# A change to a kernel

A Trainium2 kernel in raw Bass. Each change is traced through the code before it is run; then its result is given, and at the end why.

## The inputs

From the reference program:

~~~python
kernel_name = 'mk_adaln_d1_jaxref_r4_ee8f5a'
_drawn_inputs = setup_inputs
def setup_inputs(seed: int=0):
    np.random.seed(seed)
    _w = jnp.asarray
    def _L0_attn_setup():
        import jax, jax.numpy as jnp
        import numpy as np
        DIM = 256
        HEADS = 16
        HEAD_DIM = DIM // HEADS
        SCALE = float(HEAD_DIM ** (-0.25))
        ROPE_BASE = 10000.0
        def apply_rope(x):
            B, N, H, D = x.shape
            half = D // 2
            inv_freq = 1.0 / ROPE_BASE ** (jnp.arange(half, dtype=jnp.float32) / half)
            freqs = jnp.arange(N, dtype=jnp.float32)[:, None] * inv_freq[None, :]
            cos = jnp.cos(freqs)[None, :, None, :].astype(x.dtype)
            sin = jnp.sin(freqs)[None, :, None, :].astype(x.dtype)
            x1, x2 = (x[..., :half], x[..., half:])
            return jnp.concatenate([x1 * cos - x2 * sin, x1 * sin + x2 * cos], axis=-1)
        key = jax.random.key(seed)
        k1, k2, k3 = jax.random.split(key, 3)
        x = jax.random.normal(k1, (4, 1024, DIM), dtype=jnp.float32)
        w_qkv = jax.random.normal(k2, (DIM, 3 * DIM), dtype=jnp.float32) * 0.02
        w_out = jax.random.normal(k3, (DIM, DIM), dtype=jnp.float32) * 0.02
        return {'x': x, 'w_qkv': w_qkv, 'w_out': w_out}
    _L0_attn_in = _L0_attn_setup()
    def _L0_ffn_setup():
        import jax, jax.numpy as jnp
        import numpy as np
        B, S, D, H, E = (2, 512, 256, 1024, 8)
        key = jax.random.key(seed)
        k0, k1, k2, k3 = jax.random.split(key, 4)
        x = jax.random.normal(k0, (B, S, D), dtype=jnp.float32)
        router_w = jax.random.normal(k1, (E, D), dtype=jnp.float32) * 0.02
        w1 = jax.random.normal(k2, (E, D, H), dtype=jnp.float32) * 0.02
        w2 = jax.random.normal(k3, (E, H, D), dtype=jnp.float32) * 0.02
        return {'x': x, 'router_w': router_w, 'w1': w1, 'w2': w2}
    _L0_ffn_in = _L0_ffn_setup()
    _L0_c = _w((lambda *s: np.random.randn(*s).astype(np.float32) * 0.05)(8, 256))
    _L0_wmod = _w((lambda *s: np.random.randn(*s).astype(np.float32) * 0.05)(256, 6 * 256) * 256 ** (-0.5))
    _d = {'L0_attn_x': _L0_attn_in['x'], 'L0_attn_w_qkv': _L0_attn_in['w_qkv'], 'L0_attn_w_out': _L0_attn_in['w_out'], 'L0_ffn_router_w': _L0_ffn_in['router_w'], 'L0_ffn_w1': _L0_ffn_in['w1'], 'L0_ffn_w2': _L0_ffn_in['w2'], 'L0_c': _L0_c, 'L0_wmod': _L0_wmod}
    _x0 = _d['L0_attn_x']
    _d['L0_attn_x'] = jax.random.normal(jax.random.fold_in(jax.random.key(seed), 1), (8, 512, 256), dtype=_x0.dtype)
    del _x0
    return _d
def setup_inputs(seed=0):
    import zlib
    import numpy as np
    out = dict(_drawn_inputs(seed))
    spreads = {}
    factors = {'L0_attn_w_qkv': 8.0,
     'L0_attn_w_out': 8.0,
     'L0_ffn_router_w': 3.299,
     'L0_ffn_w1': 2.946,
     'L0_ffn_w2': 2.867,
     'L0_c': 2.839,
     'L0_wmod': 2.832}
    for name, (base, spread) in spreads.items():
        noise = np.random.default_rng([zlib.crc32(name.encode()), seed]).standard_normal(out[name].shape)
        drawn = base * np.exp(spread * noise) if base else spread * noise
        out[name] = jnp.asarray(drawn.astype(out[name].dtype))
    for name, factor in factors.items():
        out[name] = (out[name] * factor).astype(out[name].dtype)
    return out
~~~

## The kernel

This version passes the check below. Parts that the changes do not touch are left out, as marked.

~~~python
from contextlib import ExitStack
import numpy as np
import concourse.bass as bass
from concourse import mybir
ALU = mybir.AluOpType
ACT = mybir.ActivationFunctionType
AX_X = mybir.AxisListType.X
F32 = mybir.dt.float32
F16 = mybir.dt.float16
BF16 = mybir.dt.bfloat16
I32 = mybir.dt.int32
U32 = mybir.dt.uint32
P = 128
B, S, D = 8, 512, 256
NH, HD = 16, 16
E, H = 8, 1024
KT = D // P
MT = H // P
CPB = S // P
NC = B * CPB
T = B * S
VW = HD + 1
HG = 8
EW = KT * H
PIECE = 2 * EW // CPB
CUT = PIECE // 2
MAXB = (2 * T + E * (P - 1)) // P
UC = 8
TB = -(-MAXB // UC) * UC
LN_EPS = 1e-5
MASKED = -1e30
DEN_MIN = 1e-6
TOP_EPS = 1e-9
GATE_MIN = 0.25
WS = 64.0
Q_SCALE = float(HD ** -0.25)
ORDER_PE = (("aT", 4), ("ear", 3), ("sc1", 3), ("pj", 4), ("hT", 0), ("h2T", 6), ("pv0", 3), ("Tk", 2), ("pv1", 3),
            ("v", 0), ("state", 2), ("Tq", 2), ("lg", 6), ("sc0", 2), ("qk", 0))
ORDER_DVE = (("st", 0), ("st2", 5), ("mv", 0), ("mv2", 5), ("ve", 0), ("stl", 3), ("f", 2), ("nb", 0), ("sl0", 3),
             ("alo", 4), ("rope", 1), ("t1", 4), ("sl1", 3), ("hlo", 0), ("wlo", 2), ("den", 3), ("rec", 3),
             ("vlo", 0), ("at", 3))
ORDER_POOL = (("rs", 0), ("xm", 0), ("h", 0), ("slo", 2), ("R", 1), ("xm2", 5), ("x1", 4), ("h2", 5))
ORDER_ACT = (("exp", 2), ("sh0", 3), ("xn", 0), ("ahi", 4), ("shi", 2), ("sh1", 3), ("xn2", 5), ("hhi", 0),
             ("whi", 1), ("kTs", 2), ("h2Te", 6), ("vhi", 0), ("sth", 2), ("qTs", 2), ("lge", 6))
ORDER_SP = (("ldx", 0), ("ld", 2), ("moda", 2), ("modg", 6), ("modb", 7), ("modgb", 6), ("ro", 6), ("gb", 6), ("so", 5))
NORM2 = 5
BOTH_NORMS = ("ve", "rs", "nb")
LAG_C = 2
NOWHERE = 2 * T
OUT = -3e38
ROUND = 1.5 * 2 ** 23
HALF_DOWN = 0.5 - 0.5 / P
GB = 8
TG = 8
AHEAD = 5
SHARE_AHEAD = 1
class At:
    def __init__(self, b, c, unroll):
        self.unroll, self.b, self.c = unroll, b + c // unroll, c % unroll
        self.n = self.b * unroll + self.c
        self.p = self.c % 2
        self.pairs = self.b * (unroll // 2) + self.c // 2
    def slot(self, count):
        return self.c % count, self.b * (self.unroll // count) + self.c // count
    def back(self, k):
        return At(self.b, self.c - k, self.unroll)
    def inside(self, count):
        return not isinstance(self.n, int) or 0 <= self.n < count
def wait(eng, sem, value, most=None):
    if isinstance(value, int):
        if most is not None:
            value = min(value, most)
        if value <= 0:
            return
    eng.wait_ge(sem, value)
def adaln_block(nc, x, w_qkv, w_out, router_w, w1, w2, c_in, wmod, rope_cos, rope_sin, out):
    ctx = ExitStack()
    with ctx:
        def sb(name, shape, dt=F32):
            return ctx.enter_context(nc.sbuf_tensor(name, shape, dt))
        def sem(name):
            return ctx.enter_context(nc.semaphore(name))
        bank = [ctx.enter_context(nc.psum_tensor(f"bank{i}", [P, 512], F32)) for i in range(3)]
        hidden = [ctx.enter_context(nc.psum_tensor(f"hidden{g}", [P, 2, 512], F32)) for g in range(2)]
        bank += [hidden[g][:, i, :] for g in range(2) for i in range(2)]
        bank.append(ctx.enter_context(nc.psum_tensor("bank7", [P, 512], F32)))
        mod_d = nc.dram_tensor("mod_rows", (B, 6 * D), F32, kind="Internal").ap()
        rows_d = nc.dram_tensor("ffn_rows", (T, 2 * D), F32, kind="Internal").ap()
        rows_v = rows_d.rearrange("(p i) d -> p i d", i=NC)
        share_d = nc.dram_tensor("shares", (T, E), F32, kind="Internal").ap()
        w1s = [[[sb(f"w1{part}_k{k}_{g}", [P, E * CUT], F16) for g in range(2)] for k in range(KT)]
               for part in ("hi", "lo")]
        w2s = [sb(f"w2_{j}", [P, E * 2 * CUT], F16) for j in range(MT // 2)]
        stage = sb("stage", [P, 2, PIECE])
        ident = sb("ident", [P, P])
        ident16 = sb("ident16", [P, P], F16)
        ident_b = sb("ident_b", [P, P], BF16)
        later = sb("later", [P, P], BF16)
        upto = sb("upto", [P, P], F16)
        ones = sb("ones", [P, P], F16)
        minus_half = sb("minus_half", [P, 2])
        cos_t = sb("cos_t", [P, CPB, HD // 2])
        sin_t = sb("sin_t", [P, CPB, 2, HD // 2])
        wqhi = sb("wqhi", [P, KT, 3 * D], F16)
        wqlo = sb("wqlo", [P, KT, 3 * D], F16)
        wohi = sb("wohi", [P, KT, D], F16)
        wolo = sb("wolo", [P, KT, D], F16)
        rw32 = sb("rw32", [P, KT, E])
        am = sb("am", [P, 2, 2, 4 * P])
        am_flat = am[:, :, :, :].rearrange("p g o n -> p (g o n)")
        mod_a = am_flat[:, 0:4 * D]
        mod_g, mod_gb = am_flat[:, 4 * D:6 * D], am_flat[:, 6 * D:8 * D]
        mod_b = sb("mod_b", [P, 4 * D])
        logits = sb("logits", [P, E, NC])
        xt = sb("xt", [P, 2 * CPB * D])
        st = sb("st", [P, 2, 6])
        mv = sb("mv", [P, 2, 2])
        var = sb("var", [P, 2])
        rstd = sb("rstd", [P, 2])
        nb = sb("nb", [P, 2])
        h = sb("h", [P, D])
        hT = sb("hT", [P, 2, 2, D], F16)
        ra = sb("ra", [P, 2 * D])
        rb = sb("rb", [P, 2 * D])
        feat = sb("feat", [P, 2 * D])
        v16 = sb("v16", [P, CPB, 2, NH, VW], F16)
        qst = sb("qst", [P, NH, 4, HD], F16)
        kst = sb("kst", [P, NH, 4, HD], F16)
        qstT = sb("qstT", [P, 8 * P], F16)
        kstT = sb("kstT", [P, 8 * P], F16)
        amhi = sb("amhi", [P, 2, 2, 4 * P], F16)
        amlo = sb("amlo", [P, 2, 2, 4 * P], F16)
        state = sb("state", [P, 2, 2, NH * VW], F16)
        den = sb("den", [P, NH])
        attn = sb("attn", [P, D])
        aT = sb("aT", [P, 2, D], F16)
        x1 = sb("x1", [P, 2, D])
        h2 = sb("h2", [P, 2, D])
        h2T = sb("h2T", [P, D])
        places = sb("places", [P, P], F16)
        blocks = sb("blocks", [P, TB], F16)
        rev = sb("rev", [P, E, NC], F16)
        chunks_before = sb("chunks_before", [P, E // 2, NC + 1], F16)
        row_id = sb("row_id", [P, NC])
        id16 = sb("id16", [P, NC, 2], F16)
        small = feat[:, 0:8 * NC].rearrange("p (k i) -> p k i", k=8)
        slots = ra[:, 0:4 * NC].rearrange("p (u k i) -> p u k i", u=2, k=2)
        in_block, in_place = (ra[:, (4 + u) * NC:(5 + u) * NC].bitcast(F16) for u in range(2))
        w_q = wqlo[:, :, :].rearrange("p k n -> p (k n)").bitcast(F32)
        block_e, sidx, e_row = (w_q[:, i * TB:(i + 1) * TB] for i in range(3))
        index = w_q[:, 3 * TB:5 * TB].bitcast(I32).rearrange("p (j u) -> p j u", u=2)
        block_e, sidx = (t.bitcast(I32) for t in (block_e, sidx))
        share = w_q[:, 5 * TB:5 * TB + GB]
        shares = wqhi[:, :, :].rearrange("p k n -> p (k n)").bitcast(F32)[:, 0:E * NC]
        gi = sb("gi", [P, GB, 2], U32)
        si = sb("si", [P, GB], U32)
        def halves(t):
            return t.rearrange("p (q n) -> p q n", q=2)
        xg = [t[:, q * 2 * D:(q + 1) * 2 * D] for t in (xt, stage[:, :, :].rearrange("p q n -> p (q n)"))
              for q in range(GB // 2)]
        h_low = (feat[:, :], rb[:, :])
        y_low, y_sum = ra[:, 0:D], ra[:, D:2 * D]
        g32 = am[:, :, :, :].rearrange("p g o n -> p g (o n)")
        ghi = halves(amhi[:, :, :, :].rearrange("p g o n -> p (g o n)"))
        glo = halves(amlo[:, :, :, :].rearrange("p g o n -> p (g o n)"))
        x16 = qstT[:, :].rearrange("p (q n) -> p q n", q=2)
        xs = kstT[:, :].rearrange("p (q n) -> p q n", q=2)
        yw = x1
        places_in = (am_flat.bitcast(F16), *(t[:, :, :, :].rearrange("p g o n -> p (g o n)") for t in (amhi, amlo)))
        blocks_in = (xt[:, :].bitcast(F16), rb[:, :].bitcast(F16))
        v_flat = v16[:, :, :, :, :].rearrange("p c i h w -> p (c i h w)")
        places_by_tile = v_flat[:, 0:P * TG].rearrange("p (n t) -> p n t", t=TG)
        blocks_by_tile = v_flat[:, P * TG:(P + TB) * TG].rearrange("p (n t) -> p n t", t=TG)
        def group_of(parts, g, n):
            for part in parts:
                if g < part.shape[1] // (n * TG):
                    return part[:, g * n * TG:(g + 1) * n * TG].rearrange("p (n t) -> p n t", t=TG)
                g -= part.shape[1] // (n * TG)
        def late(t, lo, n, rows=P):
            half = t.shape[1] // 2
            return t[:, half:2 * half].bitcast(F32)[0:rows, lo:lo + n]
        wmod_raw = [[late(w2s[(k * 3 + j) // 4], (k * 3 + j) % 4 * 512, 512) for j in range(3)] for k in range(KT)]
        wq_raw = [late(w2s[1], 1024, 3 * D), late(w2s[2], 0, 3 * D)]
        wo_raw = late(w2s[2], 768, KT * D).rearrange("p (k n) -> p k n", k=KT)
        rw_raw = late(w2s[2], 1280, D, E)
        c_raw = late(w2s[2], 1536, D, B)
        c_exp = late(w2s[2], 1792, KT * B).rearrange("p (k b) -> p k b", k=KT)
        mod_s = (late(w2s[3], 0, 4 * D, B), late(w1s[1][0][0], 0, 2 * D, B))
        batch0 = late(w2s[2], 1824, P, B)
        iota_i = late(w2s[3], 1152, P).bitcast(I32)
        tile_i = late(w2s[3], 1280, NC).bitcast(I32)
        rev_i = late(w2s[3], 1344, E * NC).bitcast(I32)
        cT = late(w2s[3], 1312, KT * B).rearrange("p (k b) -> p k b", k=KT)
        gate_s = late(w1s[1][0][0], 512, 2 * D, B).rearrange("p (q n) -> p q n", q=2)
        gate_a = late(w1s[1][0][1], 0, 2 * D, B).rearrange("p (q n) -> p q n", q=2)
        flat = stage[:, :, :].rearrange("p q n -> p (q n)")
        def by_expert(t):
            return t.rearrange("p (e i) -> p e i", e=E)
        masked, places_e = (by_expert(flat[:, 256 * k:256 * (k + 1)]) for k in range(2))
        halves16 = flat[:, 512:1024].bitcast(F16)
        ranked, first, second, chosen = (by_expert(halves16[:, 256 * k:256 * (k + 1)]) for k in range(4))
        chosen_flat = halves16[:, 768:1024]
        totals = flat[:, 1024:1152].bitcast(F16).rearrange("p (k n) -> p k n", k=2)
        odds = flat[:, 1280:1792].rearrange("p (k n) -> p k n", k=2)
        odds4 = odds.rearrange("p k (u n) -> p k u n", u=2)
        odd_sum = flat[:, 1792:2048].rearrange("p (k n) -> p k n", k=2)
        fits = mod_b[:, 0:E * TB].rearrange("p (e j) -> p e j", e=E)
        def counters(prefix, names):
            return {k: sem(prefix + k) for k in names.split()}
        a_ = counters("a_", "st mv ve rs nb xn xm h hT hhi hlo v vhi vlo qk rope R exp f shi slo Tq qTs Tk kTs"
                            " state sth stl ear sc0 sh0 sl0 sc1 sh1 sl1 pv0 pv1 den rec at aT ahi alo pj"
                            " t1 x1 st2 mv2 xn2 xm2 h2 h2T h2Te lg lge whi wlo")
        s_x = [sem(f"s_x{c}") for c in range(CPB)]
        s_moda = sem("s_moda")
        s_modb = sem("s_modb")
        s_modg = sem("s_modg")
        s_gb = sem("s_gb")
        s_modgb = sem("s_modgb")
        s_w = [sem("s_w0"), sem("s_w1")]
        s_out = [sem("s_out0"), sem("s_out1")]
        s_row = [sem("s_row0"), sem("s_row1")]
        s_ld = {k: sem("s_ld_" + k) for k in ("c", "wmod0", "wmod", "wq", "wo", "rw", "cos", "sin")}
        s_pool = sem("s_pool")
        s_dve = sem("s_dve")
        s_pe = sem("s_pe")
        s_act = sem("s_act")
        s_ms = sem("s_ms")
        b_ = counters("b_", "block tile")
        s_carry = sem("s_carry")
        c_ = counters("c_", "gi xh xl xT xTe hA hB lA lB sA sB gA gB glA glB y yl ys yw")
        s_g = [sem(f"s_g{q}") for q in range(GB)]
        s_h = [sem(f"s_h{q}") for q in range(GB)]
        s_shares = sem("s_shares")
        s_sc = sem("s_sc")
        x_rows = x.rearrange("b s d -> (b s) d")
        out_rows = out.rearrange("b s d -> (b s) d")
        w1_v = w1.rearrange("e (k p) h -> p e k h", p=P)
        w2_v = w2.rearrange("e (m p) d -> p e m d", p=P)
        MOD = {k: i * D for i, k in enumerate(("sa", "ca", "ga", "sb", "cb", "gb"))}
        def x_slot(a):
            return xt[:, bass.ds((a.b % 2) * (CPB * D) + a.c * D, D)]
        def own(t, u):
            return t.rearrange("p (j u w) -> p j u w", u=2, w=VW)[64 * u:64 * u + 64, :, u, :]
        def steps_of(order, works):
            def step(a):
                for name, lag in order:
                    m = a.back(lag)
                    if m.inside(NC + NORM2 if name in BOTH_NORMS else NC):
                        works[name](m)
            return step
        def steps_a(eng, step, order, after=None, when=0):
            for c in range(2 * CPB):
                step(At(0, c, CPB))
                if c == when and after:
                    after()
            with eng.Fori(2, B - 1) as b:
                for c in range(CPB):
                    step(At(b, c, CPB))
            for c in range(CPB + max(lag for _, lag in order)):
                step(At(B - 1, c, CPB))
        def steps_c(eng, step):
            for c in range(UC):
                step(At(0, c, UC))
            with eng.Fori(1, MAXB // UC) as b:
                for c in range(UC):
                    step(At(b, c, UC))
            for c in range(MAXB % UC + LAG_C):
                step(At(MAXB // UC, c, UC))
        class Chain:
            def __init__(self, eng, sem_):
                self.eng, self.sem, self.n = eng, sem_, 0
            def __call__(self, ins):
                self.n += 1
                ins.then_inc(self.sem, 1)
                self.eng.wait_ge(self.sem, self.n)
        def piece(a, part, half):
            if a.c < KT:
                return w1s[part][a.c][half][:, bass.ds(a.b * CUT, CUT)].rearrange("p (m n) -> p m n", m=2)
            return w2s[2 * (a.c - KT) + half][:, bass.ds(a.b * 2 * CUT, 2 * CUT)].rearrange(
                "p (m q n) -> p m q n", m=2, q=2)[:, :, part, :]
        def staged(a, half):
            return stage[:, a.p, half * CUT:(half + 1) * CUT].rearrange("p (m n) -> p m n", m=2)
        lg_ps = bank[1][:, D:D + E]
        def quarters(g):
            return hidden[g][:, :, :].rearrange("p i (m q n) -> p (i m) q n", m=2, q=2)
        def four(t):
            return t.rearrange("p (m n) -> p m n", m=4)
        block = ctx.enter_context(nc.Block())
        marks = {}
        def carry(eng):
            eng.sem_inc(s_carry, 1)
        POOL_CONST = 18
        POOL_TWO, POOL_EROW = 39, 52
        POOL_IDENT = 4
        ACT_EXP, ACT_ROWS, ACT_WQ, ACT_WO, ACT_TILES, ACT_EXP2, ACT_TOTAL = 1, 2, 4, 5, 7, 8, 9
        MOD_BANK = (1, 5, 6)
        PE_C, PE_MOD_A, PE_ROWS, PE_MOD, PE_TOTAL, PE_RANK, PE_TABLE = 1, 2, 3, 4, 5, 6, 7
        @block.vector
        def _(dve):
# ... lines 300 to 313 left out
            def weight_low(raw, hi, lo):
                link(v.scalar_tensor_tensor(out=lo, in0=raw, scalar=WS, in1=hi, op0=ALU.mult, op1=ALU.subtract))
            def rest_of_modulation():
# ... lines 317 to 324 left out
                link(v.tensor_scalar(gate_s, gates, 0.0, -1e30, ALU.is_lt, ALU.mult))
                for q, k in enumerate(("ga", "gb")):
                    o = MOD[k]
                    link(v.scalar_tensor_tensor(out=mod_s[o // (4 * D)][:, o % (4 * D):o % (4 * D) + D],
# ... lines 329 to 335 left out
            def stats(src, k, done):
                v.bn_stats(st[:, k, :], src).then_inc(a_[done], 1)
            def mean_var(m, k, ready, done):
                wait(dve, a_[ready], m.n + 1)
                carry(dve)
                v.bn_aggr(mv[:, k, :], st[:, k, :]).then_inc(a_[done], 1)
            def steadied(m):
                wait(dve, a_["mv"], m.n + 1, NC)
                wait(dve, a_["mv2"], m.n - NORM2 + 1)
                wait(dve, a_["rs"], m.n)
                v.tensor_scalar(var[:, :], mv[:, :, 1], LN_EPS, None, ALU.add).then_inc(a_["ve"], 1)
            def offset(m):
                wait(dve, a_["rs"], m.n + 1)
                wait(dve, a_["xn"], m.n, NC)
                wait(dve, a_["xn2"], m.n - NORM2)
                v.scalar_tensor_tensor(out=nb[:, :], in0=mv[:, :, 0], scalar=-1.0, in1=rstd[:, :],
                                       op0=ALU.mult, op1=ALU.mult).then_inc(a_["nb"], 1)
                if isinstance(m.n, int) and m.n == 0:
                    for k in range(KT):
                        dve.wait_ge(s_act, ACT_ROWS + 1 + k)
                        weight_low(wq_raw[k], wqhi[:, k, :], wqlo[:, k, :])
                    marks["wq"] = link.n
            def first_stats(m):
                wait(dve, s_x[m.c], 16 * (m.b + 1))
                stats(x_slot(m), 0, "st")
            def h_rest(m):
                wait(dve, a_["hhi"], m.n + 1)
                v.tensor_tensor(hT[:, m.p, 1, :], bank[0][:, 0:D], hT[:, m.p, 0, :], ALU.subtract)\
                    .then_inc(a_["hlo"], 1)
                if isinstance(m.n, int) and m.n == 0:
                    dve.wait_ge(s_act, ACT_WO)
                    weight_low(wo_raw, wohi[:, :, :], wolo[:, :, :])
                    marks["wo"] = link.n
            def v_low(m):
                wait(dve, a_["vhi"], m.n + 1)
                v.scalar_tensor_tensor(out=v16[:, m.c, 1, :, 0:HD],
                                       in0=bank[2][:, 0:D].rearrange("p (h d) -> p h d", d=HD), scalar=1.0 / WS,
                                       in1=v16[:, m.c, 0, :, 0:HD], op0=ALU.mult, op1=ALU.subtract)\
                    .then_inc(a_["vlo"], 1)
# ... lines 375 to 389 left out
            def features(m):
                wait(dve, a_["exp"], m.n + 1)
                v.scalar_tensor_tensor(out=feat[:, :], in0=feat[:, :], scalar=1.0, in1=rb[:, :],
                                       op0=ALU.min, op1=ALU.add).then_inc(a_["f"], 1)
            def scores_low(m, g):
                wait(dve, a_[f"sh{g}"], m.n + 1)
                v.scalar_tensor_tensor(out=amlo[:, g, :, :], in0=hidden[1][:, :, :], scalar=0.0,
                                       in1=amhi[:, g, :, :], op0=ALU.max, op1=ALU.subtract)\
                    .then_inc(a_[f"sl{g}"], 1)
            def state_low(m):
                if m.c == CPB - 1:
                    return
                wait(dve, a_["sth"], (CPB - 1) * m.b + m.c + 1)
                for u in range(2):
                    last = v.tensor_tensor(own(state[:, m.p, 1, :], u), own(bank[4][:, 0:NH * VW], u),
                                           own(state[:, m.p, 0, :], u), ALU.subtract)
                last.then_inc(a_["stl"], 1)
            sums = bank[7][:, 0:NH * VW].rearrange("p (h w) -> p h w", w=VW)
            def denominator(m):
                wait(dve, a_["pv1"], m.n + 1)
                wait(dve, a_["at"], m.n)
                v.tensor_scalar(den[:, :], sums[:, :, HD], DEN_MIN, None, ALU.max).then_inc(a_["den"], 1)
            def reciprocal(m):
                wait(dve, a_["den"], m.n + 1)
                v.reciprocal(den[:, :], den[:, :]).then_inc(a_["rec"], 1)
            def quotient(m):
                wait(dve, a_["rec"], m.n + 1)
                wait(dve, a_["aT"], m.n)
                v.tensor_tensor(attn[:, :].rearrange("p (h d) -> p h d", d=HD), sums[:, :, 0:HD],
                                den[:, :].rearrange("p (h u) -> p h u", u=1).broadcast_to([P, NH, HD]),
                                ALU.mult).then_inc(a_["at"], 1)
            def attention_low(m):
                wait(dve, a_["ahi"], m.n + 1)
                v.tensor_tensor(aT[:, 1, :], bank[0][:, D:2 * D], aT[:, 0, :], ALU.subtract).then_inc(a_["alo"], 1)
            def gated(m):
                wait(dve, a_["pj"], m.n + 1)
                wait(dve, s_out[m.p], 16 * m.pairs)
                wait(dve, s_modg, 16 * (m.b + 1))
                carry(dve)
                v.scalar_tensor_tensor(out=x1[:, m.p, :], in0=bank[2][:, D:2 * D], scalar=1.0 / WS,
                                       in1=mod_g[:, bass.ds((m.b % 2) * D, D)], op0=ALU.mult, op1=ALU.mult)\
                    .then_inc(a_["t1"], 1)
            def second_stats(m):
                wait(dve, a_["x1"], m.n + 1)
                stats(x1[:, m.p, :], 1, "st2")
            def weights_low(m):
                wait(dve, a_["whi"], m.n + 1)
                carry(dve)
                for half in range(2):
                    last = v.scalar_tensor_tensor(out=piece(m, 1, half), in0=staged(m, half), scalar=WS,
                                                  in1=piece(m, 0, half), op0=ALU.mult, op1=ALU.subtract)
                last.then_inc(a_["wlo"], 1)
# ... lines 442 to 449 left out
            def over_e(t):
                return t.rearrange("p e i -> p i e")
            def each_e(r):
                return r.rearrange("p (u i) -> p u i", u=1).broadcast_to([P] + ec)
            def each_i(r):
                return r.rearrange("p (e u) -> p e u", u=1).broadcast_to([P] + ec)
# ... lines 456 to 488 left out
            def by_list(t):
                return t.rearrange("p (i k) -> p k i", k=2)
# ... lines 491 to 499 left out
            def spread(t, g, n):
                return t[:, g * TG:(g + 1) * TG].rearrange("p (u t) -> p u t", u=1).broadcast_to([P, n, TG])
            def block_tiles(g):
                v.tensor_tensor(group_of(blocks_in, g, TB), blocks_by_tile, spread(in_block, g, TB), ALU.is_equal)\
                    .then_inc(b_["block"], 1)
# ... lines 505 to 523 left out
            def load_gi(m):
                q, used = m.slot(GB)
                wait(dve, s_g[q], 16 * used)
                wait(dve, s_h[q], 16 * used)
                v.tensor_copy(gi[:, q, :], index[:, bass.ds(m.n, 1), :].rearrange("p j u -> p (j u)"))\
                    .then_inc(c_["gi"], 1)
# ... lines 530 to 537 left out
            G = TB // UC
# ... lines 539 to 551 left out
            def row_low(m):
                wait(dve, c_["xh"], m.n + 1)
                v.tensor_tensor(xs[:, m.p, D:2 * D], xg[m.c % GB][:, 0:D], xs[:, m.p, 0:D], ALU.subtract)\
                    .then_inc(c_["xl"], 1)
# ... lines 556 to 600 left out
            def diagonal(t):
                link(g.affine_select(out=t[:, :], in_=t[:, :], compare_op=ALU.not_equal, fill=1.0, base=0,
                                     pattern=[[-1, P]], channel_multiplier=1))
# ... lines 604 to 639 left out
            def root(m):
                wait(pool, a_["ve"], m.n + 1)
                wait(pool, a_["nb"], m.n)
                wait(pool, a_["xn"], m.n, NC)
                wait(pool, a_["xn2"], m.n - NORM2)
                g.tensor_tensor(rstd[:, :], var[:, :], minus_half[:, :], ALU.pow).then_inc(a_["rs"], 1)
            def modulated(m, dst, rows, part, op, ready, loaded, done):
                wait(pool, a_[ready], m.n + 1)
                if m.c == 0 and loaded is not None:
                    wait(pool, loaded, 16 * (m.b + (loaded is not s_moda)))
                if isinstance(m.n, int) and m.n == 0:
                    pool.wait_ge(s_act, ACT_ROWS)
                carry(pool)
                g.tensor_tensor(dst, dst, rows[:, bass.ds((m.b % 2) * 2 * D + part * D, D)], op).then_inc(a_[done], 1)
            def stack_low(m):
                wait(pool, a_["shi"], m.n + 1)
                f = feat[:, :].rearrange("p (q h u d) -> p q h u d", q=2, h=NH, u=1)
                g.tensor_tensor(qst[:, :, 1:4:2, :], f[:, 0].broadcast_to([P, NH, 2, HD]), qst[:, :, 0:3:2, :],
                                ALU.subtract)
                g.tensor_tensor(kst[:, :, 2:4, :], f[:, 1].broadcast_to([P, NH, 2, HD]), kst[:, :, 0:2, :],
                                ALU.subtract).then_inc(a_["slo"], 1)
            def residual(m):
                wait(pool, a_["t1"], m.n + 1)
                carry(pool)
                g.tensor_tensor(x1[:, m.p, :], x1[:, m.p, :], x_slot(m), ALU.add).then_inc(a_["x1"], 1)
            def rotated(m):
                wait(pool, a_["rope"], m.n + 1)
                g.tensor_tensor(ra[:, :], ra[:, :], rb[:, :], ALU.add).then_inc(a_["R"], 1)
# ... lines 668 to 674 left out
            def each_e(r):
                return r.rearrange("p (u i) -> p u i", u=1).broadcast_to([P, E, NC])
# ... lines 677 to 710 left out
            def gather(m):
                wait(pool, c_["gi"], m.n + 1)
                wait(pool, c_["yw"], m.n - GB + 1)
                carry(pool)
                q = m.c % GB
                g.indirect_dma_start(xg[q], None, rows_d,
                                     bass.IndirectOffsetOnAxis(ap=gi[:, q, 0:1], axis=0)).then_inc(s_g[q], 16)
            def gather_share(m):
                q, used = m.slot(GB)
                wait(pool, c_["gi"], m.n + 1)
                wait(pool, c_["yw"], m.n - GB + 1)
                carry(pool)
                g.indirect_dma_start(share[:, q:q + 1], None, share_rows,
                                     bass.IndirectOffsetOnAxis(ap=gi[:, q, 1:2], axis=0)).then_inc(s_h[q], 16)
# ... lines 725 to 747 left out
            def copy(out_, in_, scale=1.0):
                return v.activation(out_, in_, ACT.Copy, scale=scale)
# ... lines 750 to 757 left out
            def qkv_weights():
                act.wait_ge(s_ld["wq"], 16 * KT)
                for k in range(KT):
                    copy(wqhi[:, k, :], wq_raw[k], WS).then_inc(s_act, 1)
            def output_weights():
                act.wait_ge(s_ld["wo"], 16)
                copy(wohi[:, :, :], wo_raw, WS).then_inc(s_act, 1)
            def normalised(m, k, dst, src, ready, done):
                wait(act, a_["nb"], ready)
                carry(act)
                v.activation(dst, src, ACT.Identity, bias=nb[:, k:k + 1], scale=rstd[:, k:k + 1])\
                    .then_inc(a_[done], 1)
            def first_normalised(m):
                wait(act, a_["hT"], m.n)
                normalised(m, 0, h[:, :], x_slot(m), m.n + 1, "xn")
                if isinstance(m.n, int) and m.n == 0:
                    qkv_weights()
            def second_normalised(m):
                wait(act, a_["h2T"], m.n - 1)
                wait(act, s_row[m.p], 16 * m.pairs)
                normalised(m, 1, h2[:, m.p, :], x1[:, m.p, :], m.n + NORM2 + 1, "xn2")
            def earlier_done(m):
                prev = m.back(1)
                if prev.inside(NC) and prev.c > 0:
                    wait(act, a_["ear"], (CPB - 1) * prev.b + prev.c)
            def h_high(m):
                wait(act, a_["hT"], m.n + 1)
                wait(act, a_["qk"], m.n - 1)
                wait(act, a_["v"], m.n - 1)
                copy(hT[:, m.p, 0, :], bank[0][:, 0:D]).then_inc(a_["hhi"], 1)
                if isinstance(m.n, int) and m.n == 0:
                    output_weights()
            def v_high(m):
                wait(act, a_["v"], m.n + 1)
                wait(act, a_["pv1"], m.n - CPB + 1)
                copy(v16[:, m.c, 0, :, 0:HD], bank[2][:, 0:D].rearrange("p (h d) -> p h d", d=HD), 1.0 / WS)\
                    .then_inc(a_["vhi"], 1)
            def relu_exp(m):
                wait(act, a_["R"], m.n + 1)
                wait(act, a_["slo"], m.n)
                v.activation(rb[:, :], ra[:, :], ACT.Relu)
                v.activation(feat[:, :], ra[:, :], ACT.Exp).then_inc(a_["exp"], 1)
            def stack_high(m):
                wait(act, a_["f"], m.n + 1)
                wait(act, a_["Tq"], m.n)
                wait(act, a_["Tk"], m.n)
                prev = m.back(1)
                if prev.inside(NC) and prev.c < CPB - 1:
                    wait(act, a_["state"], (CPB - 1) * prev.b + prev.c + 1)
                f = feat[:, :].rearrange("p (q h u d) -> p q h u d", q=2, h=NH, u=1)
                copy(qst[:, :, 0:3:2, :], f[:, 0].broadcast_to([P, NH, 2, HD]))
                copy(kst[:, :, 0:2, :], f[:, 1].broadcast_to([P, NH, 2, HD])).then_inc(a_["shi"], 1)
            def q_copy(m):
                wait(act, a_["Tq"], m.n + 1)
                wait(act, a_["sc1"], m.n)
                earlier_done(m)
                copy(qstT[:, :], bank[3][:, :].bitcast(F16)).then_inc(a_["qTs"], 1)
            def k_copy(m):
                wait(act, a_["Tk"], m.n + 1)
                wait(act, a_["sc1"], m.n)
                copy(kstT[:, :], bank[3][:, :].bitcast(F16)).then_inc(a_["kTs"], 1)
            def scores_high(m, g):
                wait(act, a_[f"sc{g}"], m.n + 1)
                wait(act, a_[f"pv{g}"], m.n)
                v.activation(amhi[:, g, :, :], hidden[1][:, :, :], ACT.Relu).then_inc(a_[f"sh{g}"], 1)
            def state_high(m):
                if m.c == CPB - 1:
                    return
                wait(act, a_["state"], (CPB - 1) * m.b + m.c + 1)
                earlier_done(m)
                copy(own(state[:, m.p, 0, :], 0), own(bank[4][:, 0:NH * VW], 0))
                copy(own(state[:, m.p, 0, :], 1), own(bank[4][:, 0:NH * VW], 1)).then_inc(a_["sth"], 1)
            def attention_high(m):
                wait(act, a_["aT"], m.n + 1)
                wait(act, a_["pj"], m.n)
                copy(aT[:, 0, :], bank[0][:, D:2 * D]).then_inc(a_["ahi"], 1)
            def h2_copy(m):
                wait(act, a_["h2T"], m.n + 1)
                wait(act, a_["lg"], m.n)
                copy(h2T[:, :], bank[1][:, 0:D]).then_inc(a_["h2Te"], 1)
            def logits_out(m):
                wait(act, a_["lg"], m.n + 1)
                copy(logits[:, :, bass.ds(m.n, 1)], lg_ps.rearrange("p (e u) -> p e u", u=1)).then_inc(a_["lge"], 1)
            def weights_high(m):
                wait(act, s_w[m.p], 16 * (m.pairs + 1))
                copy(piece(m, 0, 0), staged(m, 0), WS)
                copy(piece(m, 0, 1), staged(m, 1), WS).then_inc(a_["whi"], 1)
# ... lines 845 to 855 left out
            def row_high(m):
                q, used = m.slot(GB)
                wait(act, s_g[q], 16 * (used + 1))
                wait(act, c_["xT"], m.n - 1)
                copy(xs[:, m.p, 0:D], xg[q][:, 0:D]).then_inc(c_["xh"], 1)
# ... lines 861 to 886 left out
            def mm3(dst, xhi_, xlo_, whi, wlo, start=True, stop=True):
                t.matmul(dst, xhi_, whi, start=start, stop=False)
                t.matmul(dst, xhi_, wlo, start=False, stop=False)
                return t.matmul(dst, xlo_, whi, start=False, stop=stop)
# ... lines 891 to 895 left out
            def modulation_of(j):
                for k in range(KT):
                    last = t.matmul(bank[MOD_BANK[j]][0:B, :], cT[:, k, :], wmod_raw[k][j],
                                    start=(k == 0), stop=(k == KT - 1))
                return last
# ... lines 901 to 906 left out
            def rest_of_modulation():
                pe.wait_ge(s_ld["rw"], 16)
                for k in range(KT):
                    t.transpose(bank[7][:, k * E:(k + 1) * E], rw_raw[:, k * P:(k + 1) * P], ident[0:E, 0:E])
                pe.wait_ge(s_ld["wmod"], 16 * KT * 2)
                modulation_of(1)
                modulation_of(2).then_inc(s_pe, 1)
            def bank_free(m, *users):
                for name, after in users:
                    u = m.back(-after)
                    if u.inside(NC):
                        wait(pe, a_[name], u.n + 1)
                        return
# ... lines 920 to 938 left out
            def earlier(m):
                if m.c == 0:
                    return
                wait(pe, a_["qTs"], m.n + 1)
                wait(pe, a_["at"], m.n)
                wait(pe, a_["stl"], (CPB - 1) * m.b + m.c)
                for j in range(NH // 2):
                    two = slice(2 * j * VW, (2 * j + 2) * VW)
                    for i in range(2):
                        last = t.matmul(bank[7][:, two], qstT[:, j * P:(j + 1) * P], state[:, 1 - m.p, i, two],
                                        start=(j == i == 0), stop=False, skip_group_check=True)
                last.then_inc(a_["ear"], 1)
# ... lines 951 to 964 left out
            def transpose_parts(dst, src, n=2 * KT):
                for j in range(n):
                    last = t.transpose(dst[:, :].bitcast(F16)[:, j * P:(j + 1) * P], src[:, j * P:(j + 1) * P],
                                       ident16[:, :])
                return last
            def transpose_rows(dst, src):
                for k in range(KT):
                    c_k = slice(k * P, (k + 1) * P)
                    last = t.transpose(dst[:, c_k], src[:, c_k], ident[:, :])
                return last
            def flat4(t_):
                return t_.rearrange("p h c d -> p (h c d)")
            def product(dst, xT_, whi, wlo, n):
                for k in range(KT):
                    c_k = slice(k * P, (k + 1) * P)
                    last = mm3(dst, xT_[:, 0, c_k], xT_[:, 1, c_k], whi[:, k, n], wlo[:, k, n],
                               start=(k == 0), stop=(k == KT - 1))
                return last
            def h_transpose(m):
                wait(pe, a_["h"], m.n + 1)
                bank_free(m, ("alo", -4), ("hlo", -1))
                transpose_rows(bank[0][:, 0:D], h).then_inc(a_["hT"], 1)
            def v_product(m):
                wait(pe, a_["hlo"], m.n + 1)
                if isinstance(m.n, int) and m.n == 0:
                    pe.wait_ge(s_dve, marks["wq"])
                bank_free(m, ("t1", -4), ("vlo", -1))
                product(bank[2][:, 0:D], hT[:, m.p], wqhi, wqlo, slice(2 * D, 3 * D)).then_inc(a_["v"], 1)
            def qk_product(m):
                wait(pe, a_["hlo"], m.n + 1)
                bank_free(m, ("lge", -6), ("rope", -1))
                product(bank[1][:, :], hT[:, m.p], wqhi, wqlo, slice(0, 2 * D)).then_inc(a_["qk"], 1)
            def q_transpose(m):
                wait(pe, a_["slo"], m.n + 1)
                bank_free(m, ("kTs", 0), ("qTs", -1))
                transpose_parts(bank[3], flat4(qst[:, :, :, :]), 8).then_inc(a_["Tq"], 1)
            def k_transpose(m):
                wait(pe, a_["slo"], m.n + 1)
                bank_free(m, ("qTs", -1), ("kTs", -1))
                transpose_parts(bank[3], flat4(kst[:, :, :, :]), 8).then_inc(a_["Tk"], 1)
# ... lines 1005 to 1018 left out
            def a_transpose(m):
                wait(pe, a_["at"], m.n + 1)
                bank_free(m, ("hlo", 3), ("alo", -1))
                transpose_rows(bank[0][:, D:2 * D], attn).then_inc(a_["aT"], 1)
            def projection(m):
                wait(pe, a_["alo"], m.n + 1)
                if isinstance(m.n, int) and m.n == 0:
                    pe.wait_ge(s_dve, marks["wo"])
                bank_free(m, ("vlo", 3), ("t1", -1))
                product(bank[2][:, D:2 * D], aT, wohi, wolo, slice(0, D)).then_inc(a_["pj"], 1)
            def h2_transpose(m):
                wait(pe, a_["h2"], m.n + 1)
                bank_free(m, ("rope", 5), ("lge", -1))
                transpose_rows(bank[1][:, 0:D], h2[:, m.p, :]).then_inc(a_["h2T"], 1)
            def router(m):
                wait(pe, a_["h2Te"], m.n + 1)
                bank_free(m, ("h2Te", 0), ("lge", -1))
                for k in range(KT):
                    last = t.matmul(lg_ps, h2T[:, k * P:(k + 1) * P], rw32[:, k, :], start=(k == 0),
                                    stop=(k == KT - 1), skip_group_check=True)
                last.then_inc(a_["lg"], 1)
# ... lines 1040 to 1064 left out
            def xT(m):
                wait(pe, c_["xl"], m.n + 1)
                wait(pe, c_["xTe"], m.n - 1)
                transpose_parts(bank[7 * m.p], xs[:, m.p, :]).then_inc(c_["xT"], 1)
# ... lines 1069 to 1115 left out
        def _(sp):
            def load_x(a):
                wait(sp, a_["x1"], a.n - 2 * CPB + 1)
                if isinstance(a.n, int):
                    wait(sp, a_["st"], a.n - CPB + 1)
                carry(sp)
                sp.dma_start(x_slot(a), x_rows[bass.ds(a.n * P, P), :]).then_inc(s_x[a.c], 16)
            def load_mod(dst, b, lo, n, done):
                sp.dma_start(dst[:, bass.ds((b % 2) * n * D, n * D)], mod_d[bass.ds(b, 1), lo * D:(lo + n) * D]
                             .broadcast_to([P, n * D])).then_inc(done, 16)
            def next_mod(m, used, dst, lo, n, done):
                if m.c == 0 and m.back(-CPB).inside(NC):
                    wait(sp, a_[used], m.n + 1)
                    carry(sp)
                    load_mod(dst, m.b + 1, lo, n, done)
            def next_gate_rows(m):
                if m.c == 0 and m.back(-CPB).inside(NC):
                    wait(sp, s_gb, 16 * CPB * m.b)
                    carry(sp)
                    load_mod(mod_gb, m.b + 1, 5, 1, s_modgb)
            def load_piece(a):
                wait(sp, a_["wlo"], a.n - 1)
                if a.c < KT:
                    src = w1_v[:, bass.ds(a.b, 1), a.c, :].rearrange("p e h -> p (e h)")
                    dst = stage[:, a.p, :]
                else:
                    q = MT // 2
                    src = w2_v[:, bass.ds(a.b, 1), (a.c - KT) * q:(a.c - KT + 1) * q, :].rearrange(
                        "p e m d -> p (e m) d")
                    dst = stage[:, a.p, :].rearrange("p (m d) -> p m d", m=q)
                carry(sp)
                sp.dma_start(dst, src).then_inc(s_w[a.p], 16)
            def load_wmod(j, done):
                for k in range(KT):
                    sp.dma_start(wmod_raw[k][j], wmod[k * P:(k + 1) * P, 512 * j:512 * j + 512]).then_inc(done, 16)
# ... lines 1151 to 1166 left out
            def rest_of_modulation():
                sp.wait_ge(s_dve, marks["mod"])
                sp.dma_start(mod_d[:, 2 * D:4 * D], mod_s[0][:, 2 * D:4 * D]).then_inc(s_ms, 16)
                sp.dma_start(mod_d[:, 4 * D:6 * D], mod_s[1]).then_inc(s_ms, 16)
                sp.wait_ge(s_ms, 48)
                load_mod(mod_g, 0, 2, 1, s_modg)
                load_mod(mod_b, 0, 3, 2, s_modb)
                load_mod(mod_gb, 0, 5, 1, s_modgb)
            def gate_rows(m):
                if m.c == 0:
                    wait(sp, s_modgb, 16 * (m.b + 1))
                carry(sp)
                sp.dma_start(rows_v[:, bass.ds(m.n, 1), D:2 * D].rearrange("p u d -> p (u d)"),
                             mod_gb[:, bass.ds((m.b % 2) * D, D)])\
                    .then_inc(s_gb, 16)
            def store_out(m):
                wait(sp, a_["x1"], m.n + 1)
                carry(sp)
                sp.dma_start(out_rows[bass.ds(m.n * P, P), :], x1[:, m.p, :]).then_inc(s_out[m.p], 16)
            def store_row(m):
                wait(sp, a_["h2"], m.n + 1)
                carry(sp)
                sp.dma_start(rows_v[:, bass.ds(m.n, 1), 0:D].rearrange("p u d -> p (u d)"), h2[:, m.p, :]).then_inc(s_row[m.p], 16)
            def early(m, count):
                return isinstance(m.n, int) and m.n < count
            steps_a(sp, steps_of(ORDER_SP, {
                "ldx": lambda m: None if early(m, CPB) else load_x(m), "ld": lambda m: None if early(m, 2) else load_piece(m),
                "so": store_out, "ro": store_row, "moda": lambda m: next_mod(m, "xm", mod_a, 0, 2, s_moda),
                "modg": lambda m: next_mod(m, "t1", mod_g, 2, 1, s_modg),
                "modb": lambda m: next_mod(m, "xm2", mod_b, 3, 2, s_modb), "gb": gate_rows, "modgb": next_gate_rows}),
                    ORDER_SP, rest_of_modulation, 1)
            sp.wait_ge(s_pool, marks["shares"])
            sp.dma_start(share_d.rearrange("(p i) e -> p (i e)", i=NC), shares).then_inc(s_shares, 16)
_INS = ["L0_attn_x", "L0_attn_w_qkv", "L0_attn_w_out", "L0_ffn_router_w", "L0_ffn_w1", "L0_ffn_w2",
        "L0_c", "L0_wmod"]
def rope_tables():
    hd2 = HD // 2
    inv = (np.float32(1.0) / np.float32(10000.0) ** (np.arange(hd2, dtype=np.float32) / np.float32(hd2)))
    ang = np.arange(S, dtype=np.float32)[:, None] * inv.astype(np.float32)[None, :]
    scale = np.float32(Q_SCALE / WS)
    cos, sin = np.cos(ang) * scale, np.sin(ang) * scale
    by_place = lambda t: np.ascontiguousarray(
        t.reshape((CPB, P) + t.shape[1:]).swapaxes(0, 1), dtype=np.float32)
    return by_place(cos), by_place(np.stack([-sin, sin], axis=1))
def kernel(**inputs):
    import concourse.bacc as _bacc
    from concourse.bass_utils import run_bass_kernel_spmd as _run
    nc = _bacc.Bacc("TRN2", target_bir_lowering=False, num_devices=1)
    arrays = {f"in_{name}_dram": np.ascontiguousarray(inputs[name]) for name in _INS}
    arrays["rope_cos"], arrays["rope_sin"] = rope_tables()
    args = [nc.dram_tensor(name, a.shape, mybir.dt.from_np(a.dtype), kind="ExternalInput").ap()
            for name, a in arrays.items()]
    args.append(nc.dram_tensor("out_dram", (B, S, D), F32, kind="ExternalOutput").ap())
    adaln_block(nc, *args)
    r = _run(nc, [arrays], core_ids=[0])
    return r.results[0]["out_dram"]
~~~

## The check

Each version is built for the chip and then run in the instruction-level simulator with its race detector on. The run must end, and the outputs must be finite and agree with the reference within bounds. A version can fail by a data race, a semaphore race, a deadlock, NaN or inf, wrong values, a read of memory that it has not written, or a refusal by the build. The simulator fills memory that was never written with NaN and refuses most reads of bytes that still belong to an earlier tile. The race detector takes semaphore waits and drains, with what follows from them, as order. Queue order serves between TensorE's matmuls and transposes, except in the row-tile case below; on another engine it does not order a compute instruction's write after an earlier compute instruction's read, whatever the distance. It also counts as data races, when nothing orders them, two engines on one PSUM bank and 32-partition quadrant, reads included; two matmuls from different row tiles of one tiling mode into one bank and quadrant; and two Pool instructions in which different Q7 cores both read or both write the same 16 partitions, the cores being counted from each operand's start partition. A wait on an engine's compute instruction covers its earlier compute instructions. Most reads of SBUF or PSUM bytes last written under another tensor's name are refused, padding included.

## Change 1, to the kernel above

~~~diff
--- before.py
+++ after.py
@@ -42,7 +42,7 @@
 ORDER_POOL = (("rs", 0), ("xm", 0), ("h", 0), ("slo", 2), ("R", 1), ("xm2", 5), ("x1", 4), ("h2", 5))
 ORDER_ACT = (("exp", 2), ("sh0", 3), ("xn", 0), ("ahi", 4), ("shi", 2), ("sh1", 3), ("xn2", 5), ("hhi", 0),
              ("whi", 1), ("kTs", 2), ("h2Te", 6), ("vhi", 0), ("sth", 2), ("qTs", 2), ("lge", 6))
-ORDER_SP = (("ldx", 0), ("ld", 2), ("moda", 2), ("modg", 6), ("modb", 7), ("modgb", 6), ("ro", 6), ("gb", 6), ("so", 5))
+ORDER_SP = (("ldx", 0), ("ld", 1), ("ro", 6), ("gb", 6), ("so", 5), ("moda", 2), ("modg", 5), ("modb", 6), ("modgb", 6))
 NORM2 = 5
 BOTH_NORMS = ("ve", "rs", "nb")
 LAG_C = 2
~~~

### Trace

1. The diff has one hunk, `ORDER_SP`.
   - `ld` goes from lag 2 to 1 (`stage`, `s_w`).
   - `modg` goes from 6 to 5 (`mod_g`, `s_modg`), and `modb` from 7 to 6 (`mod_b`, `s_modb`).
   - `ro`, `gb` and `so` move ahead of the modulation loads.
   - `modgb` keeps lag 6 but now follows `gb` (`mod_gb`, `s_modgb`, `s_gb`).
   - The largest lag falls from 7 to 6.

2. Trip counts. The epilogue runs `CPB + max(lag)` = 10 steps, c = 0..9, where it ran 11. At c=9, lag 6 gives n = 28+3 = 31, so the last `ro` and `gb` are issued. `so` (lag 5) reaches 31 at c=8. `modg` fires at m=0 (step 5), m=4 (step 9 overall, the first loop trip), then once per batch to m=24, which loads batch 7. At m=28, `back(-CPB)` is 32 and outside. No load is lost or doubled. The loop starts at b=2, so lag 6 at c=0 is n=2, a valid index.

3. Can `ld` overwrite a stage half in use? Piece n waits `a_["wlo"], a.n - 1`, so piece n-2, the former owner of `stage[:, a.p]`, has finished its low part. `weights_low` waits `whi`, which covers ScalarE's reads. That guard does not depend on lag. Only one load per parity can be pending, so `s_w[p]` is exact. Pieces 0 and 1 are still skipped by `early(m, 2)`; piece 2 goes out at step 3 with wlo>=1.

4. Can the earlier `ld` block SP in a cycle? At SP step s, piece s-1 needs wlo(s-3), which VectorE issues in step s-1.
   - Ahead of it, `t1`(s-5) needs `s_out` of row s-7, stored at SP step s-2.
   - `hlo`(s-1) needs ScalarE past `xn2`(s-6), which needs `s_row` of s-8, stored at SP step s-2.
   - whi(s-3) needs piece s-3, issued at SP step s-2.
   - `st`(s-1) needs x s-1, issued at step s-1.
   - Every supplier is earlier on SP, so no cycle forms through printed lines.

5. Does `rest_of_modulation`, run after step 1, meet a new block? Steps 0 and 1 hold only skipped `ldx` and `ld`, so SP arrives there as before. VectorE's counterpart is partly left out.

6. `so` waits x1(s-5) and `ro` waits h2(s-6), both Pool work of step s-1. Their inputs are t1(s-5), and xn2(s-6) with `s_modb` for a batch already loaded: batch b at step 4(b-1)+6, against first use of row 4b at Pool step 4b+5. `moda`, now later in its step, is issued at step 4b+2 for xm(4b+4). All are available in time.

7. `modg` waits t1>=m.n+1 and writes the slot of batch b-1, whose last reader is t1(4b-1), covered. For m=0, t1(0) itself waited `s_modg` 16, so load 0 has landed. `modb` is guarded likewise by xm2. The shorter lags leave both guards intact.

8. Does `gb` deadlock before `modgb`? gb(4b) waits s_modgb >= 16(b+1). Load 0 comes from `rest_of_modulation`, and load b from `modgb` at 4(b-1), four steps earlier. It is satisfiable. This wait now has only b+1 loads issued before it, where formerly load b+1 was also pending; it is tighter than before.

9. `modgb`(4b) waits `s_gb, 16 * CPB * m.b`. For b=1 that is 64, but gate_rows(4) has now been issued, so up to 80 may accumulate. Can row 4's increments stand in for row 3's while load 2 overwrites slot 0, which row 3 reads? The Trainium skill, on DMA completion, says two in-flight DMAs sharing a semaphore can mix engine increments, so on silicon the bound is loose.

10. How does the check count such increments? In the old order, `modgb`(0) issued load 1 and gb(0) then waited 16 on `s_modgb`. No earlier wait on `s_modgb` had proved load 0 finished, and load 0 and load 1 both feed it. For b=1 the same happens with 32 and load 2. That version is stated to pass, which indicates that increments from DMAs of one issuing queue are attributed in issue order. With that attribution, 64 means gate rows 0..3 have completed, and slot 0 is free for load 2. For b=0 the wait vanishes and load 1 writes untouched slot 1. The exposure in step 9 is of the same form as one removed in step 8, so it does not decide for a failure.

11. Values. Every row still gets the same batch slot, `(m.b % 2)`, and the same DRAM target, so no arithmetic changes.

12. Forecast: a pass is likelier. The riskiest wait is `wait(sp, s_gb, 16 * CPB * m.b)` ahead of the `mod_gb` load: it proves gate_rows(4b-1)'s read complete only if same-queue increments count in issue order. If they do not, a semaphore race is met first.

Verdict before the run: it passes the check (chance of passing: 62 in 100).

### Result

The version failed with a semaphore race.

~~~text
SemaphoreRace: SP (I-11778) waits for semaphore $164 s_gb >= 64, which can be met by SP (I-11651) (incremented it to 64) and also by SP (I-11731) (incremented it to 80): on hardware the wait may pass after either.
~~~

## Trying a fix

Step 9 found it: I-11731 is row 4's `gate_rows` store, which lifts `s_gb` to 80 before `next_gate_rows` for b=1 waits 64, the count I-11651 supplies. The wait must count every store now issued ahead of it: 16 more.

~~~diff
--- before.py
+++ after.py
@@ -1131,5 +1131,5 @@
             def next_gate_rows(m):
                 if m.c == 0 and m.back(-CPB).inside(NC):
-                    wait(sp, s_gb, 16 * CPB * m.b)
+                    wait(sp, s_gb, 16 * (CPB * m.b + 1))
                     carry(sp)
                     load_mod(mod_gb, m.b + 1, 5, 1, s_modgb)
~~~

With `gb` before `modgb`, rows 0 to 4b have been issued, so 16 * (4b + 1) is exact, and it covers all readers of the overwritten `mod_gb` slot. The awaited store is already issued and needs only an earlier load, so no cycle forms. `s_modgb` becomes exact too, because load b+1 follows gb(4b). The remaining risk is a fault hidden behind this one in the new lags or left-out lines. Chance of passing: 87 in 100.

The patched version passed the check.

The run confirms the count of 16 * (4b + 1) and shows no hidden fault; the patched version was not run on a chip. The patch cures the fault and keeps the changed order. It gives up the overlap of row 4b's gate store with load b+1, at row 0 too, where no wait stood.

## Why change 1 failed

Before the change `modgb` stood ahead of `gb`, so the stores issued before the wait could not lift `s_gb` past the awaited count, and the wait needed all of them. The deciding rule is in the message: one queue does not order the fifth store's increment after the fourth's. The Trainium skill's DMA page agrees for the chip: DMAs in flight on one semaphore mix their per-engine increments, so the wait is unsound there too.

The trace in hindsight. Step 10 is false: "increments from DMAs of one issuing queue are attributed in issue order". It was inferred only from the passing version's `s_modgb` waits, against the rule quoted in step 9. The message refutes it, since both increments come from SP.

Step 10's "same form" trade is no argument either, because a tighter `s_modgb` wait does nothing for `s_gb`. The count awaited is 64 and the most that can have been issued is 80, and nothing orders the fifth store's increments after the wait or after those of the first four stores; the patched version makes the two counts equal. A simulator pass does not show the passing order's `s_modgb` waits sound on a chip.

Step 12 states its condition correctly and even names the semaphore race that follows if same-queue increments do not count in issue order; its error is to forecast a pass by taking step 10's inference as the likelier case. The trip counts and the cycle check in steps 2 and 4 recount correctly.

To carry over. When a reorder moves a DMA issue ahead of a wait on that DMA's own semaphore, recount the most that can have been issued at the wait. If it exceeds the awaited value and nothing orders the extra DMA's increments after those that the wait counts, the wait does not prove that the earlier DMAs have completed, even on one issuing queue.
